# A change to a kernel

A Trainium2 kernel in raw Bass. Each change is traced through the code before it is run; then its result is given, and at the end why.

## The inputs

From the reference program:

~~~python
kernel_name = 'mk_adaln_ffn_d1_seqx_r4_ede8f9'
_drawn_inputs = setup_inputs
def setup_inputs(seed: int=0):
    np.random.seed(seed)
    _w = jnp.asarray
    def _rec_inputs():
        import jax
        import jax.numpy as jnp
        _rk = jax.random.key(seed)
        x = -0.000125 + 0.9999 * jax.random.normal(jax.random.fold_in(_rk, 1), (32, 256, 256), jnp.float32)
        _lenS = 256 - jax.random.randint(jax.random.fold_in(_rk, 7), (32,), 0, max(1, 256 // 4) + 1, jnp.int32)
        _lenS2 = 256 - jax.random.randint(jax.random.fold_in(_rk, 8), (32,), 0, max(1, 256 // 4) + 1, jnp.int32)
        cond_1024 = 0.00513981 + 1.0024 * jax.random.normal(jax.random.fold_in(_rk, 11), (32, 256), jnp.float32)
        return (x, cond_1024)
    x, cond_1024 = _rec_inputs()
    def _L0_cond_setup():
        import jax, jax.numpy as jnp
        import numpy as np
        IN_FEATURES = 256
        OUT_FEATURES = 256
        BATCH = 32
        SEQ = 256
        EPS = 1e-08
        key = jax.random.key(seed)
        k1, k2, k3 = jax.random.split(key, 3)
        Efou = jax.random.normal(k1, (BATCH, SEQ, IN_FEATURES), dtype=jnp.float32)
        y = jax.random.normal(k2, (BATCH, IN_FEATURES), dtype=jnp.float32)
        weight = jax.random.normal(k3, (IN_FEATURES, OUT_FEATURES), dtype=jnp.float32)
        return {'Efou': Efou, 'y': y, 'weight': weight}
    _L0_cond_all = _L0_cond_setup()
    _L0_cond_in = {k: v for k, v in _L0_cond_all.items() if k in ('weight',)}
    del _L0_cond_all
    def _L0_ffn_setup():
        import jax, jax.numpy as jnp
        import numpy as np
        B, S, D = (4, 512, 256)
        EXP = 4
        H = EXP * D
        E = 8
        TOP_K = 2
        key = jax.random.key(seed)
        ks = jax.random.split(key, 8)
        scale1 = 1.0 / np.sqrt(D)
        scale2 = 1.0 / np.sqrt(H)
        x = jax.random.normal(ks[0], (B, S, D), dtype=jnp.float32)
        W1 = jax.random.uniform(ks[1], (E, D, H), jnp.float32, -scale1, scale1)
        b1 = jax.random.uniform(ks[2], (E, H), jnp.float32, -scale1, scale1)
        W2 = jax.random.uniform(ks[3], (E, H, D), jnp.float32, -scale2, scale2)
        b2 = jax.random.uniform(ks[4], (E, D), jnp.float32, -scale2, scale2)
        Wr = jax.random.uniform(ks[5], (D, E), jnp.float32, -scale1, scale1)
        br = jax.random.uniform(ks[6], (E,), jnp.float32, -scale1, scale1)
        return {'input_emb': x, 'W1': W1, 'b1': b1, 'W2': W2, 'b2': b2, 'Wr': Wr, 'br': br}
    _L0_ffn_all = _L0_ffn_setup()
    _L0_ffn_in = {k: v for k, v in _L0_ffn_all.items() if k in ('W1', 'b1', 'W2', 'b2', 'Wr', 'br')}
    del _L0_ffn_all
    return {'x': x, 'cond_1024': cond_1024, 'L0_cond_weight': _L0_cond_in['weight'], 'L0_ffn_W1': _L0_ffn_in['W1'], 'L0_ffn_b1': _L0_ffn_in['b1'], 'L0_ffn_W2': _L0_ffn_in['W2'], 'L0_ffn_b2': _L0_ffn_in['b2'], 'L0_ffn_Wr': _L0_ffn_in['Wr'], 'L0_ffn_br': _L0_ffn_in['br']}
def setup_inputs(seed=0):
    import zlib
    import numpy as np
    out = dict(_drawn_inputs(seed))
    spreads = {}
    factors = {'L0_ffn_b1': 5.447, 'L0_ffn_b2': 4.419}
    for name, (base, spread) in spreads.items():
        noise = np.random.default_rng([zlib.crc32(name.encode()), seed]).standard_normal(out[name].shape)
        drawn = base * np.exp(spread * noise) if base else spread * noise
        out[name] = jnp.asarray(drawn.astype(out[name].dtype))
    for name, factor in factors.items():
        out[name] = (out[name] * factor).astype(out[name].dtype)
    return out
~~~

## The kernel

This version passes the check below. Parts that the changes do not touch are left out, as marked.

~~~python
import concourse.bass as bass
from concourse import mybir
from contextlib import ExitStack
def bass_adaln_moe_ffn(
    nc: bass.Bass,
    x: bass.AP,
    xT: bass.AP,
    condT: bass.AP,
    w: bass.AP,
    wT: bass.AP,
    wr: bass.AP,
    br: bass.AP,
# ... lines 13 to 17 left out
):
# ... lines 19 to 26 left out
    P = 128
    T, D = x.shape
    DC = D // P
    B = condT.shape[2]
    S = T // B
    ST = S // P
# ... lines 33 to 40 left out
    Q = (out.shape[0] - T) // P
    TB = Q * P
    UNITS = TOPK * T // P
    QB = 2
    TBT = QB * P
    NA = -(-(UNITS - 2 * E) // Q)
    LEFT = UNITS + E - 1 - Q * NA
    MAXB = NA + (LEFT + E) // QB
    NSC = Q * NA + QB * (MAXB - NA)
    MOVED = (Q - QB) * NA
    N_SPARE = -(-(NSC + Q) // Q)
    NHALF = -(-LEFT // QB)
    NJ = -(-T // TB)
    ZW = D + E
    EPS = 1e-8
    LAG = 2
    LAG_WIDE = 3
    NHP = 3
    NHX = 4
    HP = 2
    U = 8
# ... lines 62 to 67 stand in the diff
    D_PIECES = (0, 4, 8, 16, 24, 32)
    GT = U * ST
    NG = NT // GT
    HT = NT // 2
    N_PICK = 17
    FAR = -3.0e38
    NOWHERE = 1024.0
    JW = 2 * E * 2
    TG = P // JW
    NTG = NT // TG
    HG = NTG // 2
    BG = 512 // P
    NSEG = 3 * E
    NJ1 = T // 2 // TB
    N1 = -(-(TOPK * T // 2 - E * (TB - 1)) // TB)
    NSC1 = N1 * Q
    NB_MIN = NA + -(-(UNITS - Q * NA) // QB)
    ACT_HI = (3, 6, 7)
# ... lines 86 to 88 left out
    LATE_DVE = tuple(g for g in range(HG, NTG) if g not in LATE_ACT)
    HB = B // 2
# ... lines 91 to 94 left out
    AT_COLUMN = HB + 12
    INIT = 8
    z_rows = nc.dram_tensor("z_rows", (T + TB, ZW), f32, kind="Internal").ap()
    d_rows = nc.dram_tensor("d_rows", (B, ZW), f32, kind="Internal").ap()
    ctx = ExitStack()
    with ctx:
        def sb(name, shape, dt, stack=ctx):
            return stack.enter_context(nc.sbuf_tensor(name, shape, dt))
        def sem(name):
            return ctx.enter_context(nc.semaphore(name))
# ... lines 105 to 117 left out
        ident_r = sb("ident_r", [P, P], f32r)
# ... lines 119 to 127 left out
        early_row_hot = [sb(f"early_row_hot{g}", [P, TG, TOPK, P], bf16, early) for g in range(HG)]
# ... lines 129 to 133 left out
        cond_sb = sb("cond_sb", [P, DC, B], f32)
        ys = sb("ys", [P, DC, B], f32)
        ys2 = sb("ys2", [P, DC, B], f32)
        wr_sb = sb("wr_sb", [P, DC, E], f32)
        v = sb("v", [P, DC, B], f32)
        root = sb("root", [P, DC, B], f32)
        tables = sb("tables", [P, 1], f32)
        rough = sb("rough", [P, DC, B], f32)
        fix = sb("fix", [P, DC, B], f32)
        dT = sb("dT", [P, DC, B], f32)
# ... lines 144 to 155 left out
        before = sb("before", [P, P], bf16)
# ... lines 157 to 213 left out
        d_sb = sb("d_sb", [B, ZW], f32, stage_a)
# ... lines 215 to 226 left out
        h = [sb(f"h{i}", [P, TB], f32, stage_b) for i in range(NHP)]
        h_hi = [sb(f"h_hi{i}", [P, TB], f32r, stage_b) for i in range(NHX)]
        h_lo = [sb(f"h_lo{i}", [P, TB], f32r, stage_b) for i in range(NHX)]
        z_hi = sb("z_hi", [P, DC, TB], f32r, stage_b)
        z_lo = sb("z_lo", [P, DC, TB], f32r, stage_b)
        y = [sb("y0", [P, Q, D], f32, stage_b), y_other]
        b2_r = sb("b2_r", [P, Q, D], f32, stage_b)
        row_hot = [sb(f"row_hot{g}", [P, TG, TOPK, P], bf16, stage_b) for g in range(HG)]
# ... lines 235 to 239 left out
        col_hot_early = sb("col_hot_early", [P, HG, NSC1], bf16, stage_b)
# ... lines 241 to 247 left out
        psum = ctx.enter_context(nc.psum_tensor("psum", [P, 8, 512], f32))
        bank = [psum[:, i, :] for i in range(8)]
        d_ps, dr_ps = bank[0], bank[1]
        m_ps = [bank[2 + c] for c in range(DC)]
        m_late_ps = [bank[3][:, 0:HB * E], bank[2][:, 0:HB * E]]
        z_ps = [psum[:, (4 + ST * u) % 8:(4 + ST * u) % 8 + ST, 0:ZW] for u in range(NZ)]
        def z_at(b):
            return z_ps[b % NZ if b < HB else (b + 1) % 2]
        side = bank[2]
        rank_ps = side[:, 0:E * HT].rearrange("p (e n) -> p e n", e=E)
        total_ps = side[:, E * HT:2 * E * HT].rearrange("p (e n) -> p e n", e=E)
        col_ps, table_ps = side[:, 0:NTG], side[:, NTG:NTG + NSC]
        pick_ps = bank[3].rearrange("p (k n e) -> p k n e", k=4, e=E)
        prefer_ps, bias_ps, tie_ps, rest_ps = [pick_ps[:, k] for k in range(4)]
        rank_sum_ps = bank[3][:, 0:HT * E].rearrange("p (n e) -> p n e", e=E)
        over_ps = bank[3][:, HT * E:HT * E + 2 * TOPK * HT].rearrange("p (a k n) -> p a k n", a=2, k=TOPK)
        row_ps = bank[3][:, HT * E + 2 * TOPK * HT:HT * E + 3 * TOPK * HT].rearrange("p (k n) -> p k n", k=TOPK)
        ahead_ps = total_ps.bitcast(i32)
        n_rows = HT * E + 3 * TOPK * HT
        count_ps, full_ps = bank[3][:, n_rows:n_rows + E], bank[3][:, n_rows + E:n_rows + 2 * E]
        def part_at(g):
            if g == HG - 1:
                return bank[3][:, 0:P]
            into = [bank[0], bank[1], side, side][g // BG]
            return into[:, (g % BG) * P:(g % BG + 1) * P]
        def parts_before(g):
            if g == HG - 1:
                return HG
            return min((g // BG + 1) * BG, HG - 1) if g < HG else (g // BG + 1) * BG
# ... lines 277 to 282 stand in the diff
        s_in_wr = sem("s_in_wr")
        s_bias = sem("s_bias")
        s_const = sem("s_const")
        s_ys = sem("s_ys")
        s_sum = sem("s_sum")
        s_v = sem("s_v")
        s_root = sem("s_root")
        s_tables = sem("s_tables")
        s_d = sem("s_d")
        s_dr = sem("s_dr")
        s_m = sem("s_m")
        s_drow = sem("s_drow")
        s_dst = sem("s_dst")
        s_drep = [sem(f"s_drep{g}") for g in range(len(D_PIECES) - 1)]
        s_w = sem("s_w")
        s_x = [sem(f"s_x{g}") for g in range(NXS)]
        s_xs = sem("s_xs")
        s_xhi = sem("s_xhi")
        s_xlo = sem("s_xlo")
# ... lines 302 to 329 left out
        s_expert_bias = sem("s_expert_bias")
        s_part = sem("s_part")
        s_psb = sem("s_psb")
        s_tab = sem("s_tab")
        s_dec = sem("s_dec")
        s_early = sem("s_early")
        s_blocks = sem("s_blocks")
        s_idx_early = sem("s_idx_early")
        s_idx = sem("s_idx")
        s_raw = [sem(f"s_raw{k}") for k in range(NQ)]
        s_whi = sem("s_whi")
        s_wlo = sem("s_wlo")
        s_idxg = sem("s_idxg")
        s_idxp = sem("s_idxp")
        s_get = sem("s_get")
        s_first = [sem(f"s_first{q}") for q in range(Q)]
        s_hhi_act = sem("s_hhi_act")
        s_put = sem("s_put")
# ... lines 348 to 353 stand in the diff
        s_h1 = sem("s_h1")
        s_relu = sem("s_relu")
        s_hhi = sem("s_hhi")
        s_hlo = sem("s_hlo")
        s_h2 = sem("s_h2")
        s_rows_done = sem("s_rows_done")
        s_low_sum = sem("s_low_sum")
        s_idx_last = sem("s_idx_last")
        s_y_last = sem("s_y_last")
        s_y = sem("s_y")
        N_CONST = 20
        N_FOLD = 2
        N_BIAS = 2
        N_EARLY = 2
        N_BLOCKS = 5
        def back(c, n=NHP):
            return n if c >= n else c + 1 + (HC - 1 - c) % n
        def tiles_of(b, tail):
# ... lines 372 to 377 left out
        def row_hot_at(g):
            if g < HG:
# ... lines 380 to 383 left out
        def row_of(b):
            return z_row[b % 2] if is_early(b) else z_row[0]
        def y_at(b):
            return y[b % 2] if isinstance(b, int) and b < N1 - 1 else y[0]
        def rows_here(eng, b, tail=False):
            if tail:
                eng.wait_ge(s_get, b * (16 * QB) + 16 * (QB + MOVED - QB))
            elif isinstance(b, int) and b == 0:
                for q in range(Q):
                    eng.wait_ge(s_first[q], 16)
# ... lines 394 to 405 left out
        def expert_of(eng, b):
            if is_early(b):
                eng.wait_ge(s_early, N_EARLY)
                return eng.value_load(early_expert[0:1, b:b + 1], min_val=0, max_val=E - 1)
            if isinstance(b, int):
                eng.wait_ge(s_blocks, N_BLOCKS)
            return eng.value_load(block_expert[0:1, ds(b, 1)], min_val=0, max_val=E - 1)
# ... lines 413 to 418 left out
        def _(sp):
            sp.dma_start(w_sb[:], w.rearrange("(c p) o -> p c o", p=P)).then_inc(s_in_w, 16)
            sp.dma_start(cond_sb[:], condT).then_inc(s_in_cond, 16)
            def load_x(j):
                if j >= NXS:
                    sp.wait_ge(s_xs, (j - NXS + 1) * XG * DC)
                sp.dma_start(x_slot(j), xT[:, :, j * XG * S:(j + 1) * XG * S]).then_inc(s_x[j % NXS], 16)
            load_x(0)
            sp.dma_start(wT_sb[:], wT.rearrange("(c p) i -> p c i", p=P)).then_inc(s_in_wT, 16)
            sp.dma_start(wr_sb[:], wr.rearrange("(c p) e -> p c e", p=P)).then_inc(s_in_wr, 16)
            for j in range(1, NXS):
                load_x(j)
            def store_z(g):
                sp.wait_ge(s_pick, (g + 1) * N_PICK)
                sp.dma_start(z_rows[ds(g * GT * P, GT * P), :].rearrange("(n p) z -> p n z", p=P),
                             z_of_group[g]).then_inc(s_zst[g], 16)
            def load_weights(e, k):
                sp.dma_start(raw[k][:], experts[e, k]).then_inc(s_raw[k], 16)
            sp.dma_start(br_rep[:], br.rearrange("(a e) -> a e", a=1).to_broadcast([P, E])).then_inc(s_bias, 16)
            sp.dma_start(weight_j[:], slot_weight).then_inc(s_bias, 16)
            sp.wait_ge(s_drow, 2)
            sp.dma_start(d_rows, d_sb[:]).then_inc(s_dst, 16)
            sp.wait_ge(s_dst, 16)
            def load_d(i):
                first, end = D_PIECES[i:i + 2]
                if first >= 2 * U:
                    sp.wait_ge(s_z, first - U)
                u = first % (2 * U)
                sp.dma_start(d_rep[:, u // U, u % U:u % U + end - first].rearrange("p b z -> p (b z)"),
# ... lines 448 to 452 left out
            load_d(2)
            load_x(7)
            load_x(8)
            load_x(9)
            load_d(3)
            load_x(10)
            load_x(11)
            load_x(12)
            load_x(13)
            load_d(4)
            store_z(0)
            load_x(14)
            load_x(15)
            store_z(1)
            load_weights(0, 0)
            sp.dma_start(b1_all[:], b1).then_inc(s_expert_bias, 16)
            sp.dma_start(b2_all[:].rearrange("p e d -> p (e d)"),
                         b2.rearrange("(a e) d -> a (e d)", a=1).to_broadcast([P, E * D])).then_inc(s_expert_bias, 16)
# ... lines 471 to 476 stand in the diff
                sp.dma_start(z_rows[T + q * P:T + (q + 1) * P, :], zero[:]).then_inc(s_spare, 16)
            sp.wait_ge(s_early, N_EARLY)
            for g in range(1, NSEG):
                if g == E + 1:
                    sp.wait_ge(s_blocks, N_BLOCKS)
                b = sp.value_load(blocks_to[0:1, g - 1:g], min_val=0, max_val=MAXB)
                for k in range(NQ):
                    sp.wait_ge(s_raw[k], g * 16)
                    sp.wait_ge(s_wlo, b * NQ + k + 1)
                    load_weights(g % E, k)
            for k in range(2):
                sp.wait_ge(s_init[k], INIT // 2 * 16)
            for k in range(NQ):
                sp.wait_ge(s_raw[k], NSEG * 16)
        @block.gpsimd
        def _(pool):
            exact = dict(allow_small_or_imprecise_dtypes=True)
            pool.memset(ident[:], 0.0).then_inc(s_const, 1)
# ... lines 495 to 510 left out
            pool.iota(steps[:], pattern=[[TB, NJ]], base=0, channel_multiplier=0, **exact).then_inc(s_const, 1)
# ... lines 512 to 518 left out
            pool.tensor_copy(ident_r[:], ident[:]).then_inc(s_const, 1)
# ... lines 520 to 522 left out
            def x_lo_of(b):
                pool.wait_ge(s_xhi, b + 1)
                pool.tensor_tensor(out=x_lo[b % NX][:], in0=x_s[b % NS][:], in1=x_hi[b % NX][:].bitcast(f32),
                                   op=ALU.subtract).then_inc(s_xlo, 1)
# ... lines 527 to 549 left out
            for b in range(HB, B):
                folded_weights(b)
            def fetch(b, index, rows):
                for q in range(Q):
                    pool.indirect_dma_start(
                        out=row_of(b)[:, q, :], out_offset=None, in_=rows,
                        in_offset=bass.IndirectOffsetOnAxis(ap=index[:, b * Q + q:b * Q + q + 1], axis=0)
                    ).then_inc(s_get if b else s_first[q], 16)
# ... lines 558 to 569 left out
            def row_free(b):
                pool.wait_ge(s_zt, b + 1)
# ... lines 572 to 643 left out
        def _(act):
            act.wait_ge(s_const, 8)
            act.activation(tables[:], zero[:, 0:1], ACT.Sqrt).then_inc(s_tables, 1)
            def x_s_of(b):
                j = b // XG
                if b % XG == 0:
                    act.wait_ge(s_x[j % NXS], (j // NXS + 1) * 16)
                for c in range(DC):
                    act.activation(x_s[b % NS][:, c, :], x_slot(j)[:, c, (b % XG) * S:(b % XG + 1) * S],
                                   ACT.Copy, scale=ys[:, c, b:b + 1]).then_inc(s_xs, 1)
            def x_hi_of(b):
                act.wait_ge(s_xs, (b + 1) * DC)
                act.activation(x_hi[b % NX][:], x_s[b % NS][:], ACT.Copy).then_inc(s_xhi, 1)
            act.wait_ge(s_ys, 1)
            def z_copy(b):
# ... lines 659 to 662 left out
                act.activation(z_of_group[g][:, u * ST:(u + 1) * ST, :], z_at(b), ACT.Copy).then_inc(s_zcopy, 1)
# ... lines 664 to 666 left out
            x_s_of(0)
            act.wait_ge(s_v, 1)
            act.activation(root[:], v[:], ACT.Sqrt).then_inc(s_root, 1)
            for b in range(HB):
                if b >= NS:
                    act.wait_ge(s_xlo, b - NS + 1)
                if b >= 1:
                    x_s_of(b)
# ... lines 675 to 682 left out
            def aways(n, r, g, half):
                if half == 0 and n >= 1:
                    act.wait_ge(s_rowhot2, n)
                for t in range(half * TG // 2, (half + 1) * TG // 2):
                    for k in range(TOPK):
                        act.activation(away[:, t, k, :], iota_row[:], ACT.Abs,
                                       bias=neg_row[:, k, (g - r * HG) * TG + t:(g - r * HG) * TG + t + 1]
                                       ).then_inc(s_away, 1)
            def row_hot_of(n):
                act.wait_ge(s_part, HG)
# ... lines 693 to 695 left out
            def hot_scaled(r, k):
                act.wait_ge(s_hot, 2 * (r + 1))
                act.activation(hot[:, k, :, 1], hot[:, k, :, 0], ACT.Copy, scale=row_no[:, 0:1]).then_inc(s_hot2, 1)
            def partial_of(g):
                act.wait_ge(s_part, parts_before(g))
                act.activation(partial[:, g * P:(g + 1) * P], part_at(g),
                               ACT.Copy, scale=weight_j[:, g:g + 1]).then_inc(s_psb, 1)
            def col_of_of(r, o, a):
                act.wait_ge(s_column, 2 * r + o + 1)
                tiles = slice(0, NT if r else HT)
                act.activation(col_of[:, tiles, a, :, o], by_tile(column[o][:, :, tiles]), ACT.Copy,
                               bias=float(o)).then_inc(s_colof, 1)
            def weights_hi(b, k, seg, fresh):
# ... lines 709 to 711 left out
                act.activation(w_hi[k][:], raw[k][:], ACT.Copy).then_inc(s_whi, 1)
            def z_hi_of(b, fresh, width=TB):
                act.wait_ge(s_zt, b + 1)
                if not fresh:
                    act.wait_ge(s_h1, b * HC)
                for c in range(DC):
                    act.activation(z_hi[:, c, 0:width], zt_ps[c][:, 0:width], ACT.Copy).then_inc(s_zhi, 1)
# ... lines 719 to 721 left out
            def second_half(b, c):
# ... lines 723 to 755 left out
                if b in (8, 9) and c == 4:
                    for g in range(BG):
                        partial_of(HG + (b - 8) * BG + g)
                if b == 9 and c in (6, 7):
                    col_of_of(1, 0, c - 6)
                if b == 10 and c in (3, 4):
                    col_of_of(1, 1, c - 3)
            def block_of_act(b, fresh, tail=False, final=False):
                wide = tail or is_early(b)
                width, n_h = (TBT, HPT) if tail else (TB, HP)
                e = expert_of(act, b)
# ... lines 767 to 769 left out
                for c in range(HC):
                    act.wait_ge(s_h1, b * HC + c + 1)
                    if not (fresh and c < NHP):
# ... lines 773 to 777 left out
                    act.activation(h[c % NHP][:, 0:width], h_ps[c % n_h][:, 0:width], ACT.Relu,
# ... lines 779 to 783 left out
                    if c == (2 if tail else 1):
                        act.wait_ge(s_rcur, b + 1)
                        for q in range(QB if tail else Q):
                            act.activation(b2_r[:, q, :], b2_all[:, ds(e, 1), :].rearrange("p a d -> p (a d)"),
                                           ACT.Copy, scale=r_cur[:, q:q + 1]).then_inc(s_b2r, 1)
                    if c == 2 and not tail:
                        weights_hi(b, 3, seg, fresh)
                    if c == (5 if wide else 4) and not final:
                        weights_hi(b + 1, 0, seg_next, False)
                    if c == 5 and not wide:
                        weights_hi(b + 1, 1, seg_next, False)
                    if is_early(b):
                        second_half(b, c)
                if final:
                    return
                z_hi_of(b + 1, False, width)
                if wide:
                    weights_hi(b + 1, 1, seg_next, False)
            for b in range(HB, HB + NS - 1):
                act.wait_ge(s_zps, b - NS + 1)
                x_s_of(b)
            for b in range(HB, B - NZ):
                z_copy(b)
                if b in AT_SCALED:
                    hot_scaled(0, AT_SCALED.index(b))
# ... lines 809 to 825 stand in the diff
            z_copy(B - 3)
# ... lines 827 to 833 stand in the diff
            with act.Fori(N1, NA) as b:
                block_of_act(b, False)
            last = last_of(act)
            with act.Fori(NA, last) as b:
                block_of_act(b, False, True)
            block_of_act(last, False, True, True)
        @block.vector
        def _(dve):
            done = {}
            def step(ins, s):
                done[s.name] = done.get(s.name, 0) + 1
                ins.then_inc(s, 1)
                dve.wait_ge(s, done[s.name])
            dve.wait_ge(s_in_cond, 16)
            step(dve.tensor_scalar(ys[:], cond_sb[:], float(D) ** -0.5, None, ALU.mult), s_ys)
            dve.tensor_tensor(out=ys2[:], in0=ys[:], in1=ys[:], op=ALU.mult).then_inc(s_ys, 1)
            dve.wait_ge(s_in_w, 16)
            dve.tensor_tensor(out=w2_sb[:], in0=w_sb[:], in1=w_sb[:], op=ALU.mult).then_inc(s_ys, 1)
            def w_m_lo(u):
                for c in range(DC):
                    dve.tensor_tensor(out=w_m[u][:, 1, c, 0:D], in0=w_sb[:, c, :],
                                      in1=w_m[u][:, 0, c, 0:D].bitcast(f32), op=ALU.subtract).then_inc(s_w, 1)
# ... lines 856 to 861 left out
            step(dve.tensor_scalar(v[:], d_ps[:, 0:DC * B].rearrange("p (c b) -> p c b", c=DC), EPS, None, ALU.add), s_v)
# ... lines 863 to 877 left out
            for c in range(DC):
                dve.tensor_copy(d_sb[:, c * P:(c + 1) * P], dr_ps[0:B, c * P:(c + 1) * P]).then_inc(s_drow, 1)
# ... lines 880 to 883 left out
            for c in range(DC):
                dve.tensor_tensor(out=m_all[:, 1, c, :], in0=m_ps[c][:, 0:HB * E],
                                  in1=m_all[:, 0, c, :].bitcast(f32), op=ALU.subtract).then_inc(s_w, 1)
# ... lines 887 to 896 left out
            def z_of(b):
# ... lines 898 to 901 left out
                dve.tensor_tensor(out=z_of_group[g][:, u * ST:(u + 1) * ST, :], in0=z_at(b),
                                  in1=d_rep[:, g % 2, u:u + 1, :].to_broadcast([P, ST, ZW]), op=ALU.mult).then_inc(s_z, 1)
            def pick_step(n, g):
# ... lines 905 to 919 left out
                if n == 1:
                    dve.wait_ge(s_z, min(g + 1, 2) * U)
                    if g == 2:
                        dve.wait_ge(s_zcopy, B - HB)
# ... lines 924 to 932 left out
                if n == 3:
                    ins = dve.tensor_tensor(out=logit_g, in0=rest, in1=over_e(top), op=ALU.subtract)
# ... lines 935 to 977 left out
            def position(n, r):
# ... lines 979 to 988 left out
                if n == 2:
                    signal(dve.tensor_tensor(out=ahead[:] if r else ahead_ps, in0=incl[r][:], in1=total_ps,
                                             op=ALU.subtract), s_place)
# ... lines 992 to 1007 left out
                if n == 9:
                    dve.scalar_tensor_tensor(out=neg_row[:], in0=over[:, 0], scalar=float(P), in1=place[:],
                                             op0=ALU.mult, op1=ALU.subtract).then_inc(s_negrow, 1)
                    signal(dve.scalar_tensor_tensor(out=row[:] if r else row_ps, in0=over[:, 0], scalar=-float(P),
                                                    in1=place[:], op0=ALU.mult, op1=ALU.add), s_place)
                if n in (10, 11):
                    if r:
                        dve.wait_ge(s_part, HG)
# ... lines 1016 to 1022 left out
            def row_hot_of(r, g):
                if r:
                    dve.wait_ge(s_part, HG)
                t = (g - r * HG) * TG
# ... lines 1027 to 1030 left out
            def full_blocks(n):
                if n == 1:
                    signal(dve.tensor_copy(count_ps, incl[0][:, :, HT - 1]), s_block)
                    return
                last(s_block)
                if n == 2:
                    signal(dve.tensor_tensor(out=more[:, :, 0:NJ1], in0=by_expert(count_ps, NJ1),
                                             in1=steps[:, 1:NJ1 + 1].unsqueeze(1).to_broadcast([P, E, NJ1]), op=ALU.is_ge), s_block)
                if n == 3:
                    signal(dve.tensor_reduce(full_ps, more[:, :, 0:NJ1], AX.X, ALU.add), s_block)
                if n == 4:
                    signal(dve.tensor_tensor_scan(ends[:, 0:E], ones[:, 0:E], full_ps, 0.0, ALU.mult, ALU.add), s_block)
                    dve.tensor_scalar(full_q[:], full_ps, float(Q), None, ALU.mult).then_inc(s_dec, 1)
                if n == 5:
                    signal(dve.tensor_tensor(out=full_from[:], in0=ends[:, 0:E], in1=full_ps, op=ALU.subtract), s_block)
                    signal(dve.tensor_copy(full_e[:], full_ps), s_block)
            def early_tables():
                last(s_block)
                signal(dve.tensor_tensor(out=past[:], in0=blocks[:, 0:N1].unsqueeze(2).to_broadcast([P, N1, E]),
                                         in1=ends[:, 0:E].unsqueeze(1).to_broadcast([P, N1, E]), op=ALU.is_ge), s_block)
# ... lines 1051 to 1056 stand in the diff
                dve.tensor_copy(early_expert[:], ended[:, 0:N1]).then_inc(s_early, 1)
            def first_column(r):
                tiles = slice(0, NT if r else HT)
                n = NT if r else HT
                last(s_block)
                last(s_place)
                signal(dve.scalar_tensor_tensor(out=at_first[:, :, tiles], in0=by_expert(full_from[:], n), scalar=float(Q),
                                                in1=col_i[:, :, tiles], op0=ALU.mult, op1=ALU.add), s_block)
            def beyond(r, o):
                tiles = slice(0, NT if r else HT)
                n = NT if r else HT
                if r:
                    dve.wait_ge(s_colof, 4)
                dve.wait_ge(s_dec, 1)
                signal(dve.scalar_tensor_tensor(out=column[o][:, :, tiles], in0=col_i[:, :, tiles], scalar=float(o),
                                                in1=by_expert(full_q[:], n), op0=ALU.add, op1=ALU.is_ge), s_block)
            def early_column(o):
                last(s_block)
                dve.scalar_tensor_tensor(out=column[o][:, :, 0:HT], in0=column[o][:, :, 0:HT], scalar=NOWHERE,
# ... lines 1076 to 1107 left out
                row_hot_of(0, n - 1)
                full_blocks(n)
            row_hot_of(0, 5)
            row_hot_of(0, 6)
            first_column(0)
            beyond(0, 0)
            beyond(0, 1)
            early_column(0)
            early_column(1)
            dve.wait_ge(s_column, 2)
            dve.tensor_scalar(col_of[:, 0:HT, :, :, 1], by_tile(column[1][:, :, 0:HT]).unsqueeze(2).to_broadcast([P, HT, 2, E]),
                              1.0, None, ALU.add).then_inc(s_colof, 2)
            row_hot_of(0, 7)
            dve.wait_ge(s_colps, 1)
            step(dve.tensor_copy(col_j[:, 0:HG], col_ps[:, 0:HG]), s_colj)
            dve.tensor_tensor(out=col_hot_early[:], in0=iota_col[:, 0:NSC1].unsqueeze(1).to_broadcast([P, HG, NSC1]),
                              in1=col_j[:, 0:HG].unsqueeze(2).to_broadcast([P, HG, NSC1]),
                              op=ALU.is_equal).then_inc(s_colhot, 1)
# ... lines 1126 to 1131 stand in the diff
                if n == 18:
                    position(1, 1)
                if n == 19:
                    position(2, 1)
                if n == 20:
                    position(3, 1)
                if n == 21:
                    position(4, 1)
                if n == 22:
                    position(5, 1)
                if n == 23:
                    position(6, 1)
                if n == 24:
                    position(7, 1)
                if n == 25:
                    position(8, 1)
                if n == 26:
                    position(9, 1)
# ... lines 1150 to 1166 left out
                if n == 36:
                    last(s_block)
                    dve.tensor_tensor(out=late_e[:], in0=nb_e[:], in1=full_e[:], op=ALU.subtract).then_inc(s_block, 1)
                    signal(dve.scalar_tensor_tensor(out=left[:], in0=nb_e[:], scalar=-float(TB), in1=count_e[:],
# ... lines 1171 to 1180 left out
                if n == 37:
                    last(s_block)
                    dve.tensor_tensor_scan(given_to[:], ones[:, 0:E], give[:], 0.0, ALU.mult, ALU.add).then_inc(s_block, 1)
                    signal(dve.tensor_tensor(out=late_e[:], in0=late_e[:], in1=give[:], op=ALU.subtract), s_block)
# ... lines 1185 to 1201 left out
                if n == 39:
                    last(s_block)
                    signal(dve.tensor_tensor(out=late_e[:], in0=ends[:, E:2 * E], in1=ends[:, E - 1:2 * E - 1],
                                             op=ALU.subtract), s_block)
# ... lines 1206 to 1209 left out
                    dve.tensor_tensor(out=jump[:], in0=ends[:, E - 1:2 * E - 1], in1=ends[:, 0:E],
                                      op=ALU.subtract).then_inc(s_block, 1)
                    signal(dve.scalar_tensor_tensor(out=left[:], in0=late_e[:], scalar=-float(TB), in1=count_e[:],
# ... lines 1213 to 1218 left out
                if n == 40:
# ... lines 1220 to 1229 left out
                    signal(dve.scalar_tensor_tensor(out=begin[:], in0=ends[:, 2 * E - 1:NSEG - 1], scalar=float(QB), in1=whole_q[:],
                                                    op0=ALU.mult, op1=ALU.subtract), s_block)
# ... lines 1232 to 1235 left out
                    signal(dve.scalar_tensor_tensor(out=jump_tail[:], in0=jump_tail[:], scalar=float(MOVED), in1=jump[:],
                                                    op0=ALU.add, op1=ALU.subtract), s_block)
# ... lines 1238 to 1285 left out
            def weights_lo(b, k):
                dve.wait_ge(s_whi, b * NQ + k + 1)
                dve.tensor_tensor(out=w_lo[k][:], in0=raw[k][:], in1=w_hi[k][:].bitcast(f32),
                                  op=ALU.subtract).then_inc(s_wlo, 1)
            def z_lo_of(b, width=TB):
                for c in range(DC):
                    dve.wait_ge(s_zhi, b * DC + c + 1)
                    dve.tensor_tensor(out=z_lo[:, c, 0:width], in0=zt_ps[c][:, 0:width], in1=z_hi[:, c, 0:width].bitcast(f32),
                                      op=ALU.subtract).then_inc(s_zlo, 1)
            def take_weights(b, fresh, tail=False):
                tiles = QB if tail else Q
                e = expert_of(dve, b)
# ... lines 1298 to 1300 left out
                dve.tensor_copy(r_next[:, 0:tiles],
                                row_of(b)[:, 0:tiles, ds(e + D, 1)].rearrange("p q a -> p (q a)")).then_inc(s_rnext, 1)
# ... lines 1303 to 1336 left out
            def block_of_dve(b, fresh, tail=False, final=False):
                width = TBT if tail else TB
# ... lines 1339 to 1347 left out
                for c in range(HC):
# ... lines 1349 to 1355 left out
                    else:
                        dve.tensor_copy(h_hi[i][:, 0:width], h[c % NHP][:, 0:width]).then_inc(s_hhi, 1 + given)
                        given = 0
                        dve.wait_ge(s_hhi, b * HC + c + 1)
                    dve.tensor_tensor(out=h_lo[i][:, 0:width], in0=h[c % NHP][:, 0:width], in1=h_hi[i][:, 0:width].bitcast(f32),
                                      op=ALU.subtract).then_inc(s_hlo, 1)
                    if c == (0 if tail else 1):
                        weights_lo(b, 2)
                    if c == (2 if tail else 3):
                        weights_lo(b, 3)
                    if c == (4 if fresh else 3) and not final:
                        take_weights(b + 1, False, tail)
                    if c == (6 if wide else 4) and not final:
                        weights_lo(b + 1, 0)
                    if c == 5 and not wide:
                        weights_lo(b + 1, 1)
                    if is_early(b):
                        for t in TURN.get(c, ()):
                            second_half(b * 5 + t)
                if final:
                    return
# ... lines 1377 to 1386 stand in the diff
                block_of_dve(b, False)
            block_of_dve(NA, False, True)
            last_block = last_of(dve)
            with dve.Fori(NA + 1, last_block) as b:
                block_of_dve(b, False, True)
            block_of_dve(last_block, False, True, True)
            y_of(last_block, s_y_last, True)
            dve.wait_ge(s_put, last_block * (16 * QB) + 16 * (Q + MOVED + QB))
            dve.tensor_copy(r_cur[:], r_next[:]).then_inc(s_rcur, 1)
        @block.tensor
        def _(pe):
            pe.wait_ge(s_ys, 3)
            for oc in range(DC):
                for c in range(DC):
                    ins = pe.matmul(d_ps[:, oc * B:(oc + 1) * B], w2_sb[:, c, oc * P:(oc + 1) * P], ys2[:, c, :],
                                    start=(c == 0), stop=(c == DC - 1))
            ins.then_inc(s_sum, 1)
            pe.wait_ge(s_const, N_CONST)
            pe.wait_ge(s_d, 5)
            for c in range(DC):
                ins = pe.transpose(dr_ps[0:B, c * P:(c + 1) * P], dT[:, c, :], ident[:])
# ... lines 1408 to 1417 left out
            def project_plain(b, tiles=range(ST)):
                if 0 in tiles:
                    pe.wait_ge(s_xs, (b + 1) * DC)
                    pe.wait_ge(s_wf, (b - HB + 1) * N_FOLD)
                    if b < HB + 2:
                        pe.wait_ge(s_z, (b - HB) * 2 + HB - 2)
                    else:
                        pe.wait_ge(s_zcopy, b - HB - 1)
                for j in tiles:
                    for c in range(DC):
                        ins = pe.matmul(z_at(b)[:, j, :], x_s[b % NS][:, c, j * P:(j + 1) * P], w_f[b % NW][:, c, :],
                                        start=(c == 0), stop=(c == DC - 1))
                if ST - 1 in tiles:
                    ins.then_inc(s_zps, 1)
            def project(b):
# ... lines 1433 to 1438 left out
                for j in range(ST):
# ... lines 1440 to 1458 left out
            def parts(r, g):
                if g in LATE_ACT:
                    pe.wait_ge(s_rowhot2, LATE_ACT.index(g) + 1)
                else:
                    pe.wait_ge(s_rowhot, (tuple(range(HG)) + LATE_DVE).index(g) + 1)
                rows = row_hot_at(g)
                if g >= HG + BG:
                    pe.wait_ge(s_psb, HG + BG)
                for t in range(TG):
                    for k in range(TOPK):
                        ins = pe.matmul(part_at(g)[t * JW:(t + 1) * JW, :],
                                        hot[:, k, (g - r * HG) * TG + t].rearrange("p s e o -> p (s e o)"),
                                        rows[:, t, k, :], start=(k == 0), stop=(k == TOPK - 1))
                ins.then_inc(s_part, 1)
            def columns(r):
                pe.wait_ge(s_colof, 4 * (r + 1))
                for g in range(NTG if r else HG):
                    ins = pe.matmul(col_ps[:, g:g + 1],
                                    col_of[:, g * TG:(g + 1) * TG].rearrange("p t s e o -> p (t s e o)"),
                                    ident_bf[:, 0:1], start=True, stop=True)
                ins.then_inc(s_colps, 1)
            def table(r):
                groups, width = (NTG, NSC) if r else (HG, NSC1)
                pe.wait_ge(s_colhot, 1 + 4 * r)
                for g in range(groups):
                    pe.wait_ge(s_psb, g + 1)
                    ins = pe.matmul(table_ps[:, 0:width], partial[:, g * P:(g + 1) * P], (col_hot if r else col_hot_early)[:, g, :],
                                    start=(g == 0), stop=(g == groups - 1))
                ins.then_inc(s_tab, 1)
            for b in range(HB, B - NZ):
                project_plain(b)
                if b == AT_RANK:
                    ranks(0)
                if b == AT_PARTS:
                    pe.wait_ge(s_hot2, TOPK)
                    for g in range(BG):
                        parts(0, g)
# ... lines 1496 to 1508 stand in the diff
                if (b, c) == (7, 6):
                    pe.wait_ge(s_hot2, 2 * TOPK)
                    for g in range(HG, HG + BG):
                        parts(1, g)
                if (b, c) == (8, 6):
                    for g in range(HG + BG, NTG):
                        parts(1, g)
                if (b, c) == (10, 6):
                    pe.wait_ge(s_psb, NTG)
                    columns(1)
                if (b, c) == (11, 7):
                    table(1)
            def transpose_tile(b, q, c):
                return pe.transpose(zt_ps[c][:, q * P:(q + 1) * P].bitcast(f32r),
                                    row_of(b)[:, q, c * P:(c + 1) * P].bitcast(f32r), ident_r[:])
            def transpose_z(b, tail=False):
                rows_here(pe, b, tail)
                for c in range(DC):
                    for q in range(QB if tail else Q):
                        ins = transpose_tile(b, q, c)
                ins.then_inc(s_zt, 1)
# ... lines 1530 to 1535 left out
            def first_product(b, c, fresh, tail):
                width, n_h = (TBT, HPT) if tail else (TB, HP)
# ... lines 1538 to 1542 left out
                for dc in range(DC):
                    if c == 0:
                        pe.wait_ge(s_zlo, b * DC + dc + 1)
                    pe.matmul(hp, w1(w_hi, c, dc), z_hi[:, dc, 0:width], start=(dc == 0), stop=False)
                    pe.matmul(hp, w1(w_hi, c, dc), z_lo[:, dc, 0:width], start=False, stop=False)
                    ins = pe.matmul(hp, w1(w_lo, c, dc), z_hi[:, dc, 0:width], start=False, stop=(dc == DC - 1))
# ... lines 1549 to 1564 left out
            def second_product(b, c, fresh, tail):
                tiles = QB if tail else Q
                pe.wait_ge(s_hlo, b * HC + c + 1)
                if c == 0 and fresh:
                    pe.wait_ge(s_zcopy, B - HB)
# ... lines 1570 to 1582 left out
                            ins.then_inc(s_h2, 1)
                        elif c == HC - 1:
                            ins.then_inc(s_rows_done, 1)
            def block_of_pe(b, fresh, tail=False, final=False):
                lag = LAG_WIDE if tail or is_early(b) else LAG
                for c in range(HC):
                    if c == (4 if fresh else 4 if tail else 2) and not final:
                        transpose_z(b + 1, tail)
                    first_product(b, c, fresh, tail)
                    if c >= lag:
                        second_product(b, c - lag, fresh, tail)
                    if is_early(b):
                        second_half(b, c)
                if final:
                    last_products(b, lag)
                    return
                for c in range(HC - lag, HC):
                    second_product(b, c, fresh, tail)
# ... lines 1601 to 1612 stand in the diff
                block_of_pe(b, False)
            last = last_of(pe)
            with pe.Fori(NA, last) as b:
                block_of_pe(b, False, True)
            block_of_pe(last, False, True, True)
def kernel(**inputs):
    import numpy as _np
    import concourse.bacc as _bacc
    from concourse import mybir as _mybir
    from concourse.bass_utils import run_bass_kernel_spmd as _run
    P = 128
    Q = 3
    a = {k: _np.asarray(v) for k, v in inputs.items()}
    x = a["x"]
    B, S, D = x.shape
    w = a["L0_cond_weight"]
    W1, W2 = a["L0_ffn_W1"], a["L0_ffn_W2"]
    E, _, H = W1.shape
    HC, DC, NQ = H // P, D // P, 4
    q1 = W1.reshape(E, DC, P, NQ, H // NQ).transpose(0, 3, 2, 1, 4).reshape(E, NQ, P, -1)
    q2 = W2.reshape(E, NQ, HC // NQ, P, D).transpose(0, 1, 3, 2, 4).reshape(E, NQ, P, -1)
    arrays = {
        "x": x.reshape(B * S, D),
        "xT": x.reshape(B * S, DC, P).transpose(2, 1, 0),
        "condT": a["cond_1024"].reshape(B, DC, P).transpose(2, 1, 0),
# ... lines 1638 to 1645 left out
    NT = B * S // P
# ... lines 1647 to 1654 left out
    out = nc.dram_tensor("out", (B * S + Q * P, D), _mybir.dt.from_np(x.dtype), kind="ExternalOutput").ap()
    bass_adaln_moe_ffn(nc, *args, out)
    r = _run(nc, [arrays], core_ids=[0])
    return r.results[0]["out"][:B * S].reshape(B, S, D)
~~~

## The check

Each version is built for the chip and then run in the instruction-level simulator with its race detector on. The run must end, and the outputs must be finite and agree with the reference within bounds. A version can fail by a data race, a semaphore race, a deadlock, NaN or inf, wrong values, a read of memory that it has not written, or a refusal by the build. The simulator fills memory that was never written with NaN and refuses most reads of bytes that still belong to an earlier tile.

## Change 1, to the kernel above

~~~diff
--- before.py
+++ after.py
@@ -62,6 +62,7 @@
     XG = 2
     NS = 4
     NX = 4
+    FIRST_ROWS = (Q - 1) * P
     NZ = 3
     NW = 4
     NXS = 6
@@ -277,6 +278,7 @@
         h_ps = [bank[i] for i in range(HPT)]
         y_ps = [bank[NHP + q] for q in range(Q)]
         zt_ps = [bank[NHP + Q + c] for c in range(DC)]
+        zt_last = [bank[NHP - 1 + c][:, 0:P] for c in range(DC)]
         s_in_cond = sem("s_in_cond")
         s_in_w = sem("s_in_w")
         s_in_wT = sem("s_in_wT")
@@ -348,6 +350,9 @@
         s_zt = sem("s_zt")
         s_zhi = sem("s_zhi")
         s_zlo = sem("s_zlo")
+        s_zt_part = sem("s_zt_part")
+        s_zhi_part = sem("s_zhi_part")
+        s_zlo_part = sem("s_zlo_part")
         s_rnext = sem("s_rnext")
         s_rcur = sem("s_rcur")
         s_b2r = sem("s_b2r")
@@ -471,6 +476,7 @@
             sp.wait_ge(s_wf, HB * N_FOLD)
             load_weights(0, 1)
             sp.wait_ge(s_xs, B * DC)
+            sp.wait_ge(s_first[1], 16)
             for k in range(2, NQ):
                 load_weights(0, k)
             for q in range(Q):
@@ -809,17 +815,18 @@
                 if b == AT_PARTS:
                     for g in range(BG):
                         partial_of(g)
+                if b == AT_COLUMN:
+                    break
                 act.wait_ge(s_zps, b)
                 x_s_of(b + NS - 1)
                 if b == HB:
                     exps(1)
-                if b == AT_COLUMN:
-                    for a in range(2):
-                        col_of_of(0, 0, a)
+            for a in range(2):
+                col_of_of(0, 0, a)
             for g in range(BG, HG):
                 partial_of(g)
-            act.wait_ge(s_part, HG)
-            expert_of(act, 0)
+            x_s_of(B - 1)
+            act.wait_ge(s_early, N_EARLY)
             seg_first = segment_of(act, 0)
             weights_hi(0, 0, seg_first, True)
             weights_hi(0, 1, seg_first, True)
@@ -827,7 +834,12 @@
             z_copy(B - 2)
             act.wait_ge(s_bias, N_BIAS * 16)
             act.wait_ge(s_expert_bias, 2 * 16)
-            z_hi_of(0, True)
+            act.wait_ge(s_zt_part, 1)
+            for c in range(DC):
+                act.activation(z_hi[:, c, 0:FIRST_ROWS], zt_ps[c][:, 0:FIRST_ROWS], ACT.Copy).then_inc(s_zhi_part, 1)
+            act.wait_ge(s_zt, 1)
+            for c in range(DC):
+                act.activation(z_hi[:, c, FIRST_ROWS:TB], zt_last[c], ACT.Copy).then_inc(s_zhi, 1)
             z_copy(B - 1)
             for b in range(N1):
                 block_of_act(b, b == 0)
@@ -1051,6 +1063,7 @@
                 dve.tensor_copy(blocks_to[:, 0:E], ends[:, 0:E]).then_inc(s_early, 1)
                 last(s_block)
                 signal(dve.tensor_reduce(ended[:, 0:N1], past[:], AX.X, ALU.add), s_block)
+            def early_experts():
                 for k in range(NQ):
                     dve.memset(began[:, k:k + 1], 0.0).then_inc(s_wlo, 1)
                 last(s_block)
@@ -1126,6 +1139,7 @@
             early_tables()
             dve.wait_ge(s_tab, 1)
             dve.tensor_scalar(idx_early[:], table_ps[:, 0:NSC1], -1.0, None, ALU.add).then_inc(s_idx_early, 1)
+            early_experts()
             def second_half(n):
                 if n <= N_PICK:
                     pick_step(n, 2)
@@ -1377,10 +1391,18 @@
                 z_lo_of(b + 1, width)
                 if wide:
                     weights_lo(b + 1, 1)
+            dve.wait_ge(s_first[0], 16)
             weights_lo(0, 0)
             weights_lo(0, 1)
+            for c in range(DC):
+                dve.wait_ge(s_zhi_part, c + 1)
+                dve.tensor_tensor(out=z_lo[:, c, 0:FIRST_ROWS], in0=zt_ps[c][:, 0:FIRST_ROWS],
+                                  in1=z_hi[:, c, 0:FIRST_ROWS].bitcast(f32), op=ALU.subtract).then_inc(s_zlo_part, 1)
+            for c in range(DC):
+                dve.wait_ge(s_zhi, c + 1)
+                dve.tensor_tensor(out=z_lo[:, c, FIRST_ROWS:TB], in0=zt_last[c],
+                                  in1=z_hi[:, c, FIRST_ROWS:TB].bitcast(f32), op=ALU.subtract).then_inc(s_zlo, 1)
             take_weights(0, True)
-            z_lo_of(0)
             for b in range(N1):
                 block_of_dve(b, b == 0)
             with dve.Fori(N1, NA) as b:
@@ -1496,13 +1518,13 @@
                 if b == AT_MORE_PARTS:
                     for g in range(BG, HG - 1):
                         parts(0, g)
-            project_plain(B - 3, range(1))
+            project_plain(B - 3)
             columns(0)
             parts(0, HG - 1)
             table(0)
-            project_plain(B - 3, range(1, ST))
-            pe.wait_ge(s_whi, 2)
-            project_plain(B - 2)
+            project_plain(B - 2, range(1))
+            pe.wait_ge(s_whi, 1)
+            project_plain(B - 2, range(1, ST))
             def second_half(b, c):
                 if (b, c) == (3, 1):
                     ranks(1)
@@ -1601,12 +1623,17 @@
             pe.wait_ge(s_first[0], 16)
             project_plain(B - 1, range(1))
             pe.wait_ge(s_zcopy, B - HB - 1)
-            for q in range(Q):
+            for q in range(Q - 1):
                 pe.wait_ge(s_first[q], 16)
                 for c in range(DC):
                     ins = transpose_tile(0, q, c)
+            ins.then_inc(s_zt_part, 1)
+            project_plain(B - 1, range(1, ST))
+            pe.wait_ge(s_first[Q - 1], 16)
+            for c in range(DC):
+                ins = pe.transpose(zt_last[c].bitcast(f32r), row_of(0)[:, Q - 1, c * P:(c + 1) * P].bitcast(f32r),
+                                   ident_r[:])
             ins.then_inc(s_zt, 1)
-            project_plain(B - 1, range(1, ST))
             for b in range(N1):
                 block_of_pe(b, b == 0)
             with pe.Fori(N1, NA) as b:
~~~

### Trace

1. Hunks in order.
- `FIRST_ROWS` = (3−1)·128 = 256.
- `zt_last`: columns 0:128 of banks 2 and 3.
- New semaphores `s_zt_part`, `s_zhi_part`, `s_zlo_part`.
- SP: a wait on `s_first[1]` before `raw[2]`, `raw[3]` and the spare rows.
- ACT: the loop breaks at b = 28. `x_s_of(31)` moves behind `partial_of(7)`. The `s_part` wait goes, and `expert_of(act, 0)` becomes a wait on `s_early`.
- ACT: `z_hi_of(0)` splits into columns 0:256 (banks 6, 7) and 256:384 (banks 2, 3).
- DVE: `early_experts` is split off and called after `idx_early`.
- DVE: a wait on `s_first[0]`, a split `z_lo`, and `take_weights(0)` behind it.
- PE: `project_plain(29)` runs whole, sequence 30 is split around `s_whi` ≥ 1.
- PE: tiles 0 and 1 are transposed first, tile 2 goes into `zt_last`.

2. Numbers. B = 32, HB = 16, ST = 2, DC = 2, Q = 3, TB = 384, NT = 64, TG = 4, NTG = 16, HG = 8, BG = 4, `AT_COLUMN` = 28. `z_at(29)` and `z_at(31)` are banks 4, 5, while `z_at(28)` and `z_at(30)` are banks 6, 7. `y_ps` is banks 3 to 5, `zt_ps` banks 6, 7. `s_zcopy` is b − 15 after `z_copy(b)`.

3. ACT loop. It runs b = 16..28. Trip 16 makes `x_s_of(19)`, trip 22 `x_s_of(25)`, trip 27 `x_s_of(30)`. Trip 28 does `z_copy(28)` and the `AT_SCALED` and `AT_PARTS` tests, then breaks. The lost wait is `s_zps` ≥ 28. Can `x_s_of(31)` overwrite slot 3 while `project_plain(27)` reads it? `partial_of(7)` waits `s_part` ≥ 8, raised by the last matmul of `parts(0, 7)`, issued after sequences 27 to 29. The Trainium skill, "PSUM — Partial Sum Buffer", states that matmuls start and complete in program order, so slot 3 is free. The same wait stands in for the removed `act.wait_ge(s_part, HG)`. `s_xs` still ends at 64.

4. PE and ACT around the table: is there a cycle? `project_plain(29)` needs `s_xs` ≥ 60 (trip 26) and `s_zcopy` ≥ 12 (trip 27). `columns(0)` needs `s_colof` ≥ 4: two from DVE and two from `col_of_of`, right after the break. `table(0)` needs `s_psb` up to 8, and ACT issues all those partials before it waits on `s_early`. DVE passes `s_tab`, writes `idx_early`, and `early_experts` brings `s_early` to 2. ACT then runs `weights_hi(0, 0)`, which gives PE `s_whi` = 1. `raw[0]` and `raw[1]` load ahead of the new SP wait. Each wait is met by work that lies before it.

5. Sequence 30 without `s_whi` ≥ 2. Tile 0 writes bank 6 under `s_zcopy` ≥ 13, which is `z_copy(28)`, the last reader of banks 6 and 7. `s_xs` ≥ 62 came at trip 27. Tile 1 goes to bank 7 in its own `start`/`stop` group and raises `s_zps`. It reads `x_s[2]` and `w_f[2]`, which `weights_hi` does not name.

6. `early_experts`. The four `began` memsets still give `s_wlo` 1..4 before `weights_lo(0, 0)`, all from DVE. The `last(s_block)` before the `early_expert` copy moved with it, so `ended` is complete when read. `s_early` keeps its order: `blocks_to`, then `early_expert`. SP, ACT and `expert_of` all wait for 2.

7. SP's new wait. `s_first[1]` comes from `fetch(0, …)` on the Pool queue. The stores that raise `s_spare` now stand behind it. A cycle would need Pool to wait on `s_spare` before block 0's fetch, and those Pool lines are left out. In the printed lines `store_z(0)`, `store_z(1)` and the bias loads precede the wait. The weights in `raw[2]` and `raw[3]` are first used inside block 0, after `s_first`.

8. PE writes `zt_last`: who last touched banks 2 and 3?
- Bank 3, 0:128 is `part_at(7)`, read by `partial_of(7)`. `table(0)` waits `s_psb` ≥ 8 earlier on PE.
- `count_ps` and `full_ps` at column 448 of bank 3 are used in `full_blocks`, well before `col_hot_early`, whose `s_colhot` PE has awaited.
- Bank 2 holds `col_ps` (0:16) and `table_ps` (from 16). `col_j` is copied under `step`, before `s_colhot`.
- `table_ps` is read by the `idx_early` instruction. The fetch consumes that index, and PE waits `s_first[2]` ≥ 16 before the transposes. Pool's wait on `s_idx_early` is among the lines left out; the change does not alter it.
- `early_experts` touches SBUF only.
The operand is a [128, 128] f32r view inside one bank, 512 bytes per partition, with 4-byte elements. No accumulation group is open in either bank.

9. Transposes into banks 6 and 7. `pe.wait_ge(s_zcopy, B - HB - 1)` = 15 is `z_copy(30)`. Four transposes fill columns 0:256, and the last raises `s_zt_part`. ACT then reads bank 6 and bank 7, while PE writes bank 5 (`project_plain(31, range(1, ST))`, guarded by `s_zcopy` ≥ 14) and then banks 2 and 3. DVE reads bank 6 after `s_zhi_part` ≥ 1 and bank 7 after ≥ 2, each time after ACT has left that bank. For `zt_last`, ACT waits `s_zt` ≥ 1, and DVE follows with `s_zhi` ≥ 1 and ≥ 2. No two engines meet in a bank. Columns 256:384 of `zt_ps` stay unread in block 0. `s_zt` = 1, `s_zhi` = 2 and `s_zlo` = 2 after block 0, which match `b + 1` and `b * DC + c + 1` for block 1.

10. Later writers of banks 2 and 3. Non-tail blocks use `HP` = 2, so `h_ps` stays in banks 0 and 1. `second_product(0, 0)` writes `y_ps[0]`, bank 3, after `first_product(0, 0)` has waited `s_zlo` ≥ 2. That increment sits on the DVE read of `zt_last[1]`, itself behind ACT's read. `ranks(1)` writes bank 2 in block 3. DVE's `pick_step` in bank 3 comes inside `block_of_dve(0)`, behind its wait on its own `s_hlo`/`s_hhi` chain.

11. `s_zlo_part` has no printed waiter. `first_product` reads `z_lo[:, dc, 0:384]` after `s_zlo` ≥ dc + 1 only. Columns 0:256 were written by the two DVE instructions in front of those that raise `s_zlo`. `transpose_z(1)` at c = 4 rewrites banks 6 and 7 on the same footing. The Trainium skill, "VectorE: DVE Perf Modes", says the next DVE operation does not start until the pipe has emptied, and warns that this is no visibility fence for a directly following read. The reader here is another engine, released by the completion of a later DVE write. For dc = 1 one further DVE instruction lies between. For dc = 0 the order is part 0, part 1, last 0, again with one between. That intervening operation is what the page names as removing the stale read. The `z_hi` columns 0:256 reach PE through DVE's waits on `s_zhi_part`.

12. `take_weights(0, True)` only moves later; it reads `row_of(0)`, whose third tile PE awaited before `s_zt`. The DVE wait on `s_first[0]` delays `weights_lo`, which the fetch does not need in the printed lines. Three semaphores and no SBUF are added.

13. Weighing. No fault is certain on the printed lines. The riskiest new access is PE's read of `z_lo[:, dc, 0:256]`, closed by `pe.wait_ge(s_zlo, b * DC + dc + 1)` through DVE's order; a race report there is possible. A deadlock through `s_spare` is possible only by unseen lines. The version is expected to pass.

Verdict before the run: it passes the check (chance of passing: 70 in 100).

### Result

The version passed the check. It also gave the right result on a Trainium2 chip.

## Why change 1 passed

A near version failed with a data race:

~~~text
PsumBankConflict: PSUM bank conflict (core 0): PE WRITE(psum) and the earlier Activation READ(psum) both use PSUM bank 6, partitions 0-31, and nothing orders them: the earlier instruction is Activation instruction #114 and engine PE is only synchronized with Activation instructions through #113.
Prior Instruction I-1746 : ACT Activation wait:S[s_zt_part]>=1 out=[dt.float32r@z_hi_set:[[768, 128], [1, 256]]] in=[dt.float32@psum_set+3072:[[4096, 128], [1, 256]], 0, 1, 0] func=ActivationFunctionType.Copy  update:S[s_zhi_part]++1
[cut]
~~~

From that version to this one:

~~~diff
--- before.py
+++ after.py
@@ -279,4 +279,5 @@
         y_ps = [bank[NHP + q] for q in range(Q)]
         zt_ps = [bank[NHP + Q + c] for c in range(DC)]
+        zt_last = [bank[NHP - 1 + c][:, 0:P] for c in range(DC)]
         s_in_cond = sem("s_in_cond")
         s_in_w = sem("s_in_w")
@@ -839,6 +840,5 @@
             act.wait_ge(s_zt, 1)
             for c in range(DC):
-                act.wait_ge(s_zlo_part, c + 1)
-                act.activation(z_hi[:, c, FIRST_ROWS:TB], zt_ps[c][:, FIRST_ROWS:TB], ACT.Copy).then_inc(s_zhi, 1)
+                act.activation(z_hi[:, c, FIRST_ROWS:TB], zt_last[c], ACT.Copy).then_inc(s_zhi, 1)
             z_copy(B - 1)
             for b in range(N1):
@@ -1401,5 +1401,5 @@
             for c in range(DC):
                 dve.wait_ge(s_zhi, c + 1)
-                dve.tensor_tensor(out=z_lo[:, c, FIRST_ROWS:TB], in0=zt_ps[c][:, FIRST_ROWS:TB],
+                dve.tensor_tensor(out=z_lo[:, c, FIRST_ROWS:TB], in0=zt_last[c],
                                   in1=z_hi[:, c, FIRST_ROWS:TB].bitcast(f32), op=ALU.subtract).then_inc(s_zlo, 1)
             take_weights(0, True)
@@ -1632,5 +1632,6 @@
             pe.wait_ge(s_first[Q - 1], 16)
             for c in range(DC):
-                ins = transpose_tile(0, Q - 1, c)
+                ins = pe.transpose(zt_last[c].bitcast(f32r), row_of(0)[:, Q - 1, c * P:(c + 1) * P].bitcast(f32r),
+                                   ident_r[:])
             ins.then_inc(s_zt, 1)
             for b in range(N1):
~~~

The weak place is block 0's third tile. ScalarE starts reading `zt_ps[c][:, 0:FIRST_ROWS]` (banks 6, 7) at `s_zt_part` ≥ 1, while PE still has that tile to transpose and waits only on `pe.wait_ge(s_first[Q - 1], 16)`. The line that keeps it right is `zt_last = [bank[NHP - 1 + c][:, 0:P] ...]`, which sends the tile to banks 2 and 3. PE next writes banks 6 and 7 in `transpose_z(1)`, after `first_product` has waited `s_zlo` ≥ 2, behind both readers.

The rule comes from the Trainium skill, "PSUM — Partial Sum Buffer": two engines on one bank and quadrant collide even on disjoint columns. The message agrees with it.

The near version ran `transpose_tile(0, Q - 1, c)`, writing columns 256:384 of `zt_ps[c]`. I-1746 is the first `z_hi` copy: it waits on `s_zt_part`, reads 256 columns at offset 3072 = 6 × 512, bank 6, and raises `s_zhi_part`. PE never waited on that semaphore. The PE write is cut from the message, but between `s_zt_part` and `first_product`'s wait on `s_zlo` the only PE write to bank 6 is that transpose for c = 0; `project_plain(B - 1, range(1, ST))` writes bank 5. The near version's `act.wait_ge(s_zlo_part, c + 1)` held ScalarE behind VectorE and did not order PE. A chip run of the near version: not run.

The trace in hindsight. One sentence of step 10 is likely false. Step 9 decided it: after `s_zt_part`, PE writes bank 5, then banks 2 and 3, away from the readers of banks 6 and 7. Step 8 cleared banks 2 and 3. Step 13 ranked the `z_lo` read as riskiest, while the near run failed on bank 6.

Steps 7 and 8 rested on left-out Pool lines. Step 10 guessed that `pick_step(n, 2)` uses bank 3. That is likely false: bank 3 is `y_ps[0]` during the early blocks, no line printed orders the two, and the run reported no conflict there; the operands of `pick_step` are among the lines left out. Step 11 applied a same-engine statement to a PE read. The pass shows no `s_spare` deadlock and no race report for the unwaited `s_zlo_part`.

To carry over. When a PE write into a PSUM bank is split so that a reader starts on the first part, list every PE write issued after the partial increment. Check that each goes to another bank or waits on the reader, since disjoint columns of one bank and quadrant still collide.
